# A change to a kernel

A Trainium2 kernel in raw Bass. Each change is traced through the code before it is run; then its result is given, and at the end why.

## The inputs

From the reference program:

~~~python
kernel_name = 'mk_flamingo_gated_d1_seqx_r8_7691e2'
~~~

The reference program's inputs, by name, type and shape:

~~~text
x: float32 [8, 56, 128]
ctx_1024: float32 [8, 1500, 128]
g_xattn: float32 [1]
g_ffn: float32 [1]
L0_xattn_w_q: float32 [128, 128]
L0_xattn_w_k: float32 [128, 128]
L0_xattn_w_v: float32 [128, 128]
L0_xattn_w_o: float32 [128, 128]
L0_ffn_gate_w: float32 [8, 128]
L0_ffn_gate_up_w: float32 [8, 1024, 128]
L0_ffn_down_w: float32 [8, 128, 512]
~~~

## The kernel

This version passes the check below. Parts that the changes do not touch are left out, as marked.

~~~python
from contextlib import ExitStack
import concourse.bass as bass
from concourse import mybir
B, TQ, D = 8, 56, 128
TK = 1500
H, HD = 16, 8
E, F = 8, 512
EPS = 1e-5
SCALE = HD ** -0.5
TOK = B * TQ
NR = 4
RT = TOK // NR
KT = -(-TK // 128)
LAST = TK - 128 * (KT - 1)
KPAD = 128 * KT
NCH = 3
CK = 512
PARTS = [(0, CK), (CK, TK - CK)]
G, GC = 4, 4 * TQ
NP, PC = 8, 2 * TQ
SC = H * TQ
VP = 17
VW = VP * (NP - 1) + 32
HP = NP // 2
MR = 96
# ... lines 26 to 36 stand in the diff
def chunk(n):
    return CK * n, min(CK, TK - CK * n)
def max_product(n, first):
    if first and n < HP:
# ... lines 41 to 44 left out
def flamingo_block(nc, x, ctxT, g_attn, g_ffn, wqT, wkT, wvT, woT, gwT, guT, dnT, out):
    f32, f32r = mybir.dt.float32, mybir.dt.float32r
    ALU, ACT, AX = mybir.AluOpType, mybir.ActivationFunctionType, mybir.AxisListType
    with ExitStack() as stack:
        def sb(name, shape, dt=f32):
            return stack.enter_context(nc.sbuf_tensor(name, shape, dt))
        def pb(name, shape):
            return stack.enter_context(nc.psum_tensor(name, shape, f32))
        def sem(name):
            return stack.enter_context(nc.semaphore(name))
        kx = sb("kx", [128, 4, 2, KPAD], f32r)
        qx = sb("qx", [128, 2, G, GC], f32r)
        q_parts = sb("q_parts", [MR, G, TOK], f32r)
        k_high = sb("k_high", [128, KPAD], f32r)
        k_low = sb("k_low", [128, KPAD], f32r)
# ... lines 60 to 66 stand in the diff
        part_max = sb("part_max", [PC, HP, NCH])
        neg_max = sb("neg_max", [PC, HP])
        neg_max_parts = sb("neg_max_parts", [PC, 2, HP], f32r)
        wq_sb, wk_sb, wv_sb = sb("wq_sb", [D, G, MR]), sb("wk_sb", [D, D]), sb("wv_sb", [D, D])
        wo_sb = sb("wo_sb", [128, 4, D])
        gw_sb = sb("gw_sb", [D, E])
# ... lines 73 to 76 left out
        xnT = sb("xnT", [D, TOK])
# ... lines 78 to 83 left out
        gates = sb("gates", [128, 2])
        tanh_g = sb("tanh_g", [128, 2])
        ident = sb("ident", [128, 128])
# ... lines 87 to 90 left out
        pair_mask = sb("pair_mask", [2 * HP, HP])
        scratch = sb("scratch", [128, 1])
        expert_sel = sb("expert_sel", [16, E, 128], f32r)
        expert_now = sb("expert_now", [16, 2, 128], f32r)
        before = sb("before", [RT, E, E])
# ... lines 96 to 101 left out
        combT = q_parts[0:16, 0, :]
# ... lines 103 to 109 left out
        hact_parts = kx_flat[:, 12 * F:12 * F + 2 * FT * TOK].rearrange("p (j s t) -> p j s t", j=FT, s=2)
        x_high = kx_flat[:, 12 * F + 2 * FT * TOK:12 * F + (2 * FT + 1) * TOK]
        x_low = kx_flat[:, 12 * F + (2 * FT + 1) * TOK:12 * F + (2 * FT + 2) * TOK]
        x_expert_high = k_high[:, 0:2 * TOK].rearrange("p (a t) -> p a t", a=2)
# ... lines 114 to 132 stand in the diff
        ctx_begun = [sem("ctx_begun0"), sem("ctx_begun1")]
        ctx_loaded = [sem("ctx_loaded0"), sem("ctx_loaded1")]
        kx_begun = [sem("kx_begun0"), sem("kx_begun1")]
        kx_loaded = [[sem(f"kx_loaded{u}{g}") for g in range(2)] for u in range(4)]
# ... lines 137 to 139 left out
        q_done, q_high_saved, q_low_saved = map(sem, ("q_done", "q_high_saved", "q_low_saved"))
        k_done, k_saved, k_low_saved = map(sem, ("k_done", "k_saved", "k_low_saved"))
        v_done, v_saved = map(sem, ("v_done", "v_saved"))
        kx_ones, ones_moved, qx_ready = map(sem, ("kx_ones", "ones_moved", "qx_ready"))
        scores_done, exp_done, pv_done = map(sem, ("scores_done", "exp_done", "pv_done"))
        max_done, max_taken = map(sem, ("max_done", "max_taken"))
        nm_step = sem("nm_step")
        o_saved, o_norm_ready = map(sem, ("o_saved", "o_norm_ready"))
        ln_step, tanh_ready = map(sem, ("ln_step", "tanh_ready"))
        wo_done, x1_ready = map(sem, ("wo_done", "x1_ready"))
        logits_done, logits_exp, router_step, comb_ready = map(sem, ("logits_done", "logits_exp", "router_step", "comb_ready"))
        combT_done, combT_saved = map(sem, ("combT_done", "combT_saved"))
# ... lines 152 to 157 left out
        def bc(ap, shape):
            return ap.to_broadcast(shape)
        def nxt(i, par, k):
            return i + (par + k) // 2, (par + k) % 2
        def batch(i, par):
            return 2 * i + par
        def unit(i, par, h):
            return 4 * i + 2 * par + h
        def ring(u, k):
            return RING0 + RING * u + k
        def ahead(i, par, h, k):
            i1, par1 = nxt(i, par, (h + k) // 2)
            return i1, par1, (h + k) % 2
# ... lines 171 to 182 left out
        def move_keys(eng, slot, h, g, part, landed):
            start, size = part
            for row, src in ((0, k_high), (1, k_low), (2, k_high)):
                r = 32 * (2 * h + g)
                eng.dma_start(kx[32 * row:32 * row + 32, slot, g, start:start + size].bitcast(f32),
                              src[r:r + 32, start:start + size].bitcast(f32)).then_inc(landed, 16)
        @block.sync
        def _(sp):
            def move_unit(par, h):
                for g in range(2):
                    move_keys(sp, 2 * par + h, h, g, (0, TK), kx_loaded[2 * par + h][g])
            def ones_rows(slot):
                ones = kx[MR:KR, 0, 0, :].bitcast(f32).unsqueeze(1)
                sp.dma_start(kx[MR:KR, slot, :, :].bitcast(f32), bc(ones, [KR - MR, 2, KPAD])).then_inc(ones_moved, 16)
            sp.dma_start(x_sb[:, :, :], x).then_inc(x_loaded, 16)
            sp.dma_start(wk_sb[:, :], wkT).then_inc(wk_loaded, 16)
            sp.dma_start(ctx_sb[:, 0, 0:CK], ctxT[0][:, 0:CK]).then_inc(ctx_begun[0], 16)
            sp.dma_start(ctx_sb[:, 0, CK:2 * CK], ctxT[0][:, CK:2 * CK]).then_inc(ctx_begun[1], 16)
            sp.dma_start(ctx_sb[:, 0, 2 * CK:TK], ctxT[0][:, 2 * CK:TK]).then_inc(ctx_loaded[0], 16)
            sp.dma_start(ctx_sb[:, 1, 0:TK], ctxT[1]).then_inc(ctx_loaded[1], 16)
            sp.wait_ge(k_low_saved, 1)
            for g in range(2):
                move_keys(sp, 0, 0, g, PARTS[0], kx_begun[g])
            sp.wait_ge(k_low_saved, NCH)
            for g in range(2):
# ... lines 208 to 213 stand in the diff
            sp.wait_ge(v_done, NCH)
            sp.dma_start(ctx_sb[:, 0, 0:TK], ctxT[2]).then_inc(ctx_loaded[0], 16)
            sp.wait_ge(k_low_saved, 2 * NCH)
            move_unit(1, 0)
            move_unit(1, 1)
            def body(i, par, ctx_next=True):
                b = batch(i, par)
                if ctx_next:
# ... lines 222 to 230 stand in the diff
                sp.dma_start(gu_sb[:, e, :], guT[:, e, :]).then_inc(ffn_loaded, 16)
                sp.dma_start(dn_sb[:, e, :, :], dnT[:, e, :, :]).then_inc(ffn_loaded, 16)
            with sp.Fori(0, 2) as i:
# ... lines 234 to 239 left out
            sp.wait_ge(out_ready, NR)
            sp.dma_start(out, out_sb[:, :, :]).then_inc(stored, 16)
            sp.wait_ge(stored, 16)
        @block.gpsimd
        def _(pool):
# ... lines 245 to 278 left out
            def stage(b, par, h):
                block_diagonal(nc.gpsimd, b, par, h).then_inc(qx_ready, 1)
            def k_rest(b, n):
                start, size = chunk(n)
                pool.wait_ge(k_saved, 2 * (NCH * b + n + 1))
                nc.gpsimd.tensor_tensor(k_low[:, start:start + size], k_full[:, start:start + size],
                                        k_high[:, start:start + size].bitcast(f32), ALU.subtract
                                        ).then_inc(k_low_saved, 1)
            pool.wait_ge(mask_ready, 1)
            pool.wait_ge(q_low_saved, G)
# ... lines 289 to 294 left out
            for s in range(2):
                for i in range(2):
                    for j in range(4):
# ... lines 298 to 304 stand in the diff
                nc.gpsimd.tensor_tensor(o_norm[:, i, 2 * h:2 * h + 2, par, :],
                                        o_sb[:, PC * h:PC * h + PC].rearrange(half, s=2),
                                        inv_den[:, PC * h:PC * h + PC].rearrange(half, s=2), ALU.mult
# ... lines 308 to 326 stand in the diff
            def weights_rest(kind, e, par, made):
                pool.wait_ge(weights_high, made)
# ... lines 329 to 331 left out
            def select(e, par):
                nc.gpsimd.tensor_copy(expert_now[:, par, :], expert_sel[:, e, :].bitcast(f32)).then_inc(select_ready, 1)
# ... lines 334 to 343 stand in the diff
            pool.wait_ge(var_ready, 3)
            nc.gpsimd.tensor_tensor(rstd[:, NR - 1:NR], var_eps[:, NR - 1:NR], minus_half[:, NR - 1:NR], ALU.pow
                                    ).then_inc(rstd_ready, 1)
            weights_rest(GATE, 2, 0, len(FIRST_WEIGHTS))
            def expert(i, par, split_gate=True):
                e = batch(i, par)
                pool.wait_ge(up_done, FT * e + 1)
# ... lines 351 to 363 left out
        def _(act):
            act.dma_start(wq_sb[:, :, :], wqT).then_inc(wq_loaded, 16)
            act.dma_start(wv_sb[:, :], wvT).then_inc(wv_loaded, 16)
            act.dma_start(gates[:, 0:1], g_attn.partition_broadcast(128)).then_inc(g_loaded, 16)
# ... lines 368 to 374 stand in the diff
                nc.scalar.activation(k_high[:, start:start + size], bank[:, 0:size], ACT.Copy
                                     ).then_inc(k_saved, 1 if whole else 2)
                if whole:
                    nc.scalar.activation(k_full[:, start:start + size], bank[:, 0:size], ACT.Copy).then_inc(k_saved, 1)
            def keys_moved(i, par):
                for h in range(2):
                    for g in range(2):
                        act.wait_ge(kx_loaded[2 * par + h][g], MOVES * (i + 1))
            def v_copy(b, par, n):
                act.wait_ge(v_done, 3 * b + n + 1)
# ... lines 385 to 399 stand in the diff
                act.wait_ge(q_done, g + 1)
                nc.scalar.activation(q_parts[:, g, :], q_banks[g][0:MR, 0:TOK], ACT.Copy).then_inc(q_high_saved, 1)
            k_copy(0, 0, score_ps[:, 0, :], whole=False)
            act.wait_ge(xT_done, 1)
            nc.scalar.activation(xnT[:, :], misc_ps[:, 0:TOK], ACT.Copy).then_inc(xT_saved, 1)
            k_copy(0, 1, score_ps[:, 1, :], whole=False)
            q_copy(0)
            q_copy(1)
# ... lines 408 to 468 stand in the diff
            nc.scalar.activation(xnT[:, OWN:TOK], xT_ps[:, OWN:TOK], ACT.Copy).then_inc(xT_saved, 1)
# ... lines 470 to 482 stand in the diff
                def next_gelu(j):
                    if gates:
                        gelu(e + 2, par, j)
                for j in range(FT):
                    act.wait_ge(hact_full, FT * e + j + 1)
                    nc.scalar.activation(hact_parts[:, j, 0, :], hact[:, j, :], ACT.Copy).then_inc(hact_high, 1)
# ... lines 489 to 509 left out
        def _(dve):
            ln = [0]
            def layer_norm(src, turn, first, end):
# ... lines 513 to 522 left out
                dve.wait_ge(rstd_ready, turn)
                for r in range(first, end):
                    nc.vector.tensor_scalar(xn[:, r, :], src[:, r, :], mean_var[:, r, 0:1], rstd[:, r:r + 1],
                                            ALU.subtract, ALU.mult).then_inc(xn_ready, 1)
            def attended(turn, first, end):
                for r in range(first, end):
                    dve.wait_ge(wo_done, turn - 1)
                    nc.vector.scalar_tensor_tensor(x1[:, r, :], token_banks[r][0:RT, :], tanh_g[0:RT, 0:1],
                                                   x_sb[:, r, :], ALU.mult, ALU.add).then_inc(x1_ready, 1)
                dve.wait_ge(x1_ready, end)
                layer_norm(x1, turn, first, end)
            def k_rest(b, n, bank):
                start, size = chunk(n)
                dve.wait_ge(k_saved, 2 * (NCH * b + n + 1))
# ... lines 537 to 548 stand in the diff
                dve.wait_ge(nm_step, 3 * v + 1)
                nc.vector.tensor_copy(neg_max_parts[:, 0, :], neg_max[:, :]).then_inc(nm_step, 1)
                dve.wait_ge(nm_step, 3 * v + 2)
# ... lines 552 to 571 stand in the diff
            nc.vector.memset(wo_sb[:, :, :], 0.0).then_inc(wo_cleared, 1)
# ... lines 573 to 577 left out
            def q_rest(g):
                dve.wait_ge(q_high_saved, g + 1)
                low = q_parts[64:MR, g, :]
                nc.vector.tensor_tensor(low, q_banks[g][64:MR, 0:TOK], low.bitcast(f32),
                                        ALU.subtract).then_inc(q_low_saved, 1)
# ... lines 583 to 586 left out
            k_rest(0, 2, score_ps[:, 2, :])
            dve.wait_ge(mask_ready, 1)
            dve.wait_ge(q_low_saved, 2)
            block_diagonal(nc.vector, 0, 0, 0).then_inc(qx_ready, 1)
# ... lines 591 to 617 stand in the diff
                attention(i, 1, 0)
                attention(i, 1, 1)
            attention(3, 0, 0)
# ... lines 621 to 628 stand in the diff
            nc.vector.memset(zeros.bitcast(f32), 0.0).then_inc(zeros_ready, 1)
            steps = [0]
            def serial(ins):
                steps[0] += 1
# ... lines 633 to 639 stand in the diff
            dve.wait_ge(logits_exp, 1)
            serial(nc.vector.tensor_reduce(row8[:, 1, :], pr[:, :, :], AX.X, ALU.add))
            serial(nc.vector.reciprocal(row8[:, 2, :], row8[:, 1, :]))
            serial(nc.vector.tensor_tensor(pr[:, :, :], pr[:, :, :], bc(row8[:, 2, :].unsqueeze(2), big), ALU.mult))
# ... lines 644 to 702 left out
            for r in range(NR):
                dve.wait_ge(yT_done, r + 1)
                nc.vector.scalar_tensor_tensor(out_sb[:, r, :], out_banks[r][0:RT, 0:D], tanh_g[0:RT, 1:2],
                                               x1[:, r, :], ALU.mult, ALU.add).then_inc(out_ready, 1)
        @block.tensor
        def _(pe):
            def k_project(b, par, n, bank):
                start, size = chunk(n)
                nc.tensor.matmul(bank[:, 0:size], wk_sb[:, :], ctx_sb[:, par, start:start + size],
                                 start=True, stop=True).then_inc(k_done, 1)
            def v_project(par, n):
                for k in range(4):
                    t = 4 * n + k
# ... lines 716 to 738 stand in the diff
                if n == 0:
# ... lines 740 to 791 stand in the diff
            pe.wait_ge(consts, 1)
            for r in range(NR):
                pe.wait_ge(xn_ready, r + 1)
                last = nc.tensor.matmul(misc_ps[:, RT * r:RT * r + RT], xn[:, r, :], ident[0:RT, 0:RT],
                                        start=True, stop=True)
            last.then_inc(xT_done, 1)
# ... lines 798 to 806 left out
            pe.wait_ge(ctx_loaded[0], 16)
# ... lines 808 to 811 left out
            v_project(0, 0)
            pe.wait_ge(q_low_saved, 2)
            for n in range(UM):
                if n < HP and n % 2 == 0:
# ... lines 816 to 883 stand in the diff
                        last = nc.tensor.matmul(token_banks[r][0:RT, :], o_norm[:, r, n, :, :].rearrange("p b c -> p (b c)"),
                                                wo_sb[:, n, :], start=(n == 0), stop=(n == 3))
                last.then_inc(wo_done, 1)
            def transpose_tokens(first, end, ready):
                for r in range(first, end):
                    pe.wait_ge(xn_ready, ready + r + 1)
# ... lines 890 to 923 stand in the diff
                nc.tensor.matmul(out, w_high, low, start=False, stop=False, skip_group_check=True)
# ... lines 925 to 927 left out
            def gate(par, j):
                product3(gate_banks[j % 2][:, 0:TOK], *parts(GATE, par, j), x_high, x_low).then_inc(gate_done, 1)
            def spread_weight(e, par):
                pe.wait_ge(select_ready, e + 1)
                nc.tensor.matmul(max_ps[:, par, 0:TOK], expert_now[:, par, :], combT, start=True, stop=True
                                 ).then_inc(bc_done, 1)
            pe.wait_ge(x_split, 1)
            for n in range(2 * FT):
# ... lines 936 to 942 stand in the diff
                if n % FT == 0:
                    pe.wait_ge(weights_low, n // FT + 1)
# ... lines 945 to 947 left out
            pe.wait_ge(combT_saved, 1)
# ... lines 949 to 951 left out
            def expert(i, par, gates=True, more=True):
                e = batch(i, par)
                def up(j):
                    if j >= NB:
                        pe.wait_ge(hact_full, FT * e + j - NB + 1)
                    product3(up_banks[j % NB][:, 0:TOK], *parts(UP, par, j), x_expert_high[:, par, :],
                             x_expert_low[:, par, :]).then_inc(up_done, 1)
                def next_gate(j):
                    if gates:
                        pe.wait_ge(gelu_ready, FT * (e + 2) + j - 1)
# ... lines 962 to 1017 left out
~~~

## The check

Each version is built for the chip and then run in the instruction-level simulator with its race detector on. The run must end, and the outputs must be finite and agree with the reference within bounds. A version can fail by a data race, a semaphore race, a deadlock, NaN or inf, wrong values, a read of memory that it has not written, or a refusal by the build. The simulator fills memory that was never written with NaN and refuses most reads of bytes that still belong to an earlier tile.

## Change 1, to the kernel above

~~~diff
--- before.py
+++ after.py
@@ -26,11 +26,15 @@
 KR = MR + 2 * HP
 MOVES = 16 * 3
 NU = 2 * B
-PAIRS = KT // 2
-TRIOS = KT // 4
+RUN = 4
+RUNS = KT // RUN
+FIRST_EXP = 3
+FIRST_NORM = 3
 UM = NCH * HP
-RING = UM + 2
-RING0 = UM + 6
+AHEAD = UM // 2
+RING = UM + 3
+RING0 = UM + AHEAD + 3
+TAIL = 7
 NB = 3
 FT = F // 128
 OWN = (NR - 1) * RT
@@ -60,7 +64,7 @@
         k_full = sb("k_full", [128, KPAD])
         ctx_sb = sb("ctx_sb", [128, 2, KPAD])
         v_sb = sb("v_sb", [128, 2, KT, VW])
-        probs = sb("probs", [128, 4, 2, SC // 2])
+        probs = sb("probs", [128, 8, GC * 2])
         o_sb = sb("o_sb", [128, 2 * PC])
         o_norm = sb("o_norm", [128, NR, 4, 2, TQ])
         inv_den = sb("inv_den", [128, 2 * PC])
@@ -114,19 +118,19 @@
         x_expert_low = k_low[:, 0:2 * TOK].rearrange("p (a t) -> p a t", a=2)
         zeros = k_high[:, 2 * TOK:2 * TOK + 128]
         x_expert = k_full[:, 0:TOK]
-        hact = probs[:, 0:2, :, :].rearrange("p a b t -> p (a b) t")
+        hact = probs[:, 0:FT, :]
         gelu_sb = v_sb[:, :, :, :].rearrange("k a t c -> k (a t c)")[:, 0:2 * FT * TOK].rearrange(
             "p (a j t) -> p a j t", a=2, j=FT)
         yT = o_flat[:, 2 * TOK:3 * TOK]
-        score_ps = pb("score_ps", [128, 4, 512])
-        max_ps = pb("max_ps", [128, 2, 512])
+        score_ps = pb("score_ps", [128, 3, 512])
+        max_ps = pb("max_ps", [128, 3, 512])
         o_ps = pb("o_ps", [128, 512])
         misc_ps = pb("misc_ps", [128, 512])
-        q_banks = [max_ps[:, 0, :], max_ps[:, 1, :], score_ps[:, 3, :], o_ps[:, :]]
+        q_banks = [max_ps[:, 0, :], max_ps[:, 1, :], max_ps[:, 2, :], o_ps[:, :]]
         token_banks = [misc_ps[:, D * r:D * r + D] for r in range(NR)]
-        xT_ps = max_ps[:, 0, :]
+        xT_ps = max_ps[:, 1, :]
         gate_banks = [score_ps[:, 0, :], score_ps[:, 1, :]]
-        up_banks = [score_ps[:, 2, :], misc_ps[:, :], score_ps[:, 3, :]]
+        up_banks = [score_ps[:, 2, :], misc_ps[:, :], max_ps[:, 2, :]]
         out_banks = gate_banks + up_banks[0:2]
         x_loaded, wo_loaded, ffn_loaded, g_loaded = map(sem, ("x_loaded", "wo_loaded", "ffn_loaded", "g_loaded"))
         wk_loaded, wq_loaded, wv_loaded = map(sem, ("wk_loaded", "wq_loaded", "wv_loaded"))
@@ -208,6 +212,7 @@
                 move_keys(sp, 0, 0, g, PARTS[1], kx_loaded[0][g])
             sp.wait_ge(kx_ones, 1)
             sp.dma_start(kx[MR:KR, 0, 1, :].bitcast(f32), kx[MR:KR, 0, 0, :].bitcast(f32)).then_inc(ones_moved, 16)
+            move_unit(0, 1)
             ones_rows(1)
             ones_rows(2)
             ones_rows(3)
@@ -222,9 +227,9 @@
                     sp.wait_ge(v_done, NCH * (b + 2))
                     sp.dma_start(ctx_sb[:, 1 - par, 0:TK], ctxT[b + 3]).then_inc(ctx_loaded[1 - par], 16)
                 sp.wait_ge(k_low_saved, NCH * (b + 3))
-                sp.wait_ge(scores_done, PAIRS * (2 * b + 1))
+                sp.wait_ge(scores_done, KT * (2 * b + 1))
                 move_unit(par, 0)
-                sp.wait_ge(scores_done, PAIRS * (2 * b + 2))
+                sp.wait_ge(scores_done, KT * (2 * b + 2))
                 move_unit(par, 1)
                 load_expert(b)
             def load_expert(e):
@@ -298,7 +303,7 @@
                         h = 2 * (4 * s + j) + i
                         r = 32 * j + HD * i
                         pool.dma_start(wo_sb[r:r + HD, 2 * s + i, :], woT[HD * h:HD * h + HD, :]).then_inc(wo_loaded, 16)
-            def normalise(i, par, h, turn=RING - 1):
+            def normalise(i, par, h, turn=RING + RUN):
                 u = unit(i, par, h)
                 half = "p (s c) -> p s c"
                 pool.wait_ge(max_taken, ring(u, turn) + 1)
@@ -308,19 +313,19 @@
                                         ).then_inc(o_norm_ready, 1)
             def body(i, par):
                 b = batch(i, par)
-                pool.wait_ge(scores_done, PAIRS * 2 * b + 1)
+                pool.wait_ge(scores_done, KT * 2 * b + 1)
                 stage(b + 1, 1 - par, 1)
                 k_rest(b + 2, 0)
+                pool.wait_ge(scores_done, KT * (2 * b + 1))
+                stage(b + 2, par, 0)
+                k_rest(b + 2, 1)
                 normalise(i, par, 0)
-                k_rest(b + 2, 1)
                 k_rest(b + 2, 2)
-                pool.wait_ge(scores_done, PAIRS * (2 * b + 1))
-                stage(b + 2, par, 0)
                 normalise(i, par, 1)
             with pool.Fori(0, B // 2 - 1) as i:
                 body(i, 0)
                 body(i, 1)
-            pool.wait_ge(scores_done, PAIRS * (NU - 4) + 1)
+            pool.wait_ge(scores_done, KT * (NU - 4) + 1)
             stage(B - 1, 1, 1)
             normalise(3, 0, 0)
             normalise(3, 0, 1)
@@ -334,10 +339,10 @@
             pool.wait_ge(var_ready, 2)
             nc.gpsimd.tensor_tensor(rstd[:, 0:NR - 1], var_eps[:, 0:NR - 1], minus_half[:, 0:NR - 1], ALU.pow
                                     ).then_inc(rstd_ready, 1)
-            normalise(3, 1, 0, 8)
+            normalise(3, 1, 0, TAIL + 1)
             for made, (kind, e) in enumerate(FIRST_WEIGHTS[:-1]):
                 if made == 2:
-                    normalise(3, 1, 1, 9 - RING)
+                    normalise(3, 1, 1, TAIL + 2 - RING)
                 weights_rest(kind, e, e % 2, made + 1)
             pool.wait_ge(select_all, 1)
             select(0, 0)
@@ -368,7 +373,7 @@
             act.dma_start(gates[:, 1:2], g_ffn.partition_broadcast(128)).then_inc(g_loaded, 16)
             act.dma_start(gw_sb[:, :], gwT).then_inc(ffn_loaded, 16)
             act.wait_ge(scratch_ready, 1)
-            nc.scalar.activation(scratch[:, :], scratch[:, :], ACT.Exp).then_inc(exp_done, 1)
+            nc.scalar.activation(scratch[:, :], scratch[:, :], ACT.Exp).then_inc(exp_done, FIRST_EXP)
             def k_copy(b, n, bank, whole=True):
                 start, size = chunk(n)
                 act.wait_ge(k_done, NCH * b + n + 1)
@@ -385,15 +390,14 @@
                 dst = v_sb[:, par, 4 * n:4 * n + 4, 0:VP * NP].rearrange("k t (p c) -> k t p c", p=NP)[:, :, :, 0:16]
                 src = misc_ps[:, :].rearrange("k (t p c) -> k t p c", t=4, p=NP)
                 nc.scalar.activation(dst, src, ACT.Copy).then_inc(v_saved, 1)
-            def exp_pair(i, par, h, k):
-                act.wait_ge(scores_done, PAIRS * unit(i, par, h) + k + 1)
-                slot, bank = (PAIRS * h + k) % 4, 2 * (k % 2)
-                nc.scalar.activation(probs[:, slot, :, :], score_ps[:, bank:bank + 2, 0:SC // 2],
+            def exp_tile(i, par, h, t):
+                act.wait_ge(scores_done, KT * unit(i, par, h) + t + 1)
+                nc.scalar.activation(probs[:, (KT * h + t) % 8, :], score_ps[:, t % 3, 0:SC // 2],
                                      ACT.Exp, scale=SCALE).then_inc(exp_done, 1)
             def o_copy(i, par, h):
                 u = unit(i, par, h)
-                act.wait_ge(o_norm_ready, u + 1)
-                act.wait_ge(pv_done, TRIOS * (u + 1))
+                act.wait_ge(o_norm_ready, u + FIRST_NORM - 1)
+                act.wait_ge(pv_done, RUNS * (u + 1))
                 nc.scalar.activation(o_sb[:, PC * h:PC * h + PC], o_ps[:, PC * h:PC * h + PC], ACT.Copy
                                      ).then_inc(o_saved, 1)
             def q_copy(g):
@@ -408,61 +412,52 @@
             k_copy(0, 2, score_ps[:, 2, :], whole=False)
             q_copy(2)
             q_copy(3)
-            act.wait_ge(k_low_saved, NCH)
-            for g in range(2):
-                move_keys(act, 1, 1, g, (0, TK), kx_loaded[1][g])
-            act.wait_ge(g_loaded, 32)
-            nc.scalar.activation(tanh_g[:, :], gates[:, :], ACT.Tanh).then_inc(tanh_ready, 1)
             act.wait_ge(cleared, 2)
             for n in range(NCH):
                 v_copy(0, 0, n)
+            act.wait_ge(g_loaded, 32)
+            nc.scalar.activation(tanh_g[:, :], gates[:, :], ACT.Tanh).then_inc(tanh_ready, 1)
             keys_moved(0, 0)
-            k_copy(1, 0, score_ps[:, 2, :])
-            k_copy(1, 1, score_ps[:, 3, :])
-            k_copy(1, 2, misc_ps)
-            exp_pair(0, 0, 0, 0)
+            for n in range(NCH):
+                k_copy(1, n, score_ps[:, n, :])
             v_copy(1, 1, 0)
-            def evacuate(i, par, h, n):
-                if h == 0:
-                    v_copy(batch(i, par) + 1, 1 - par, n)
-                    return
-                if n == 0:
-                    keys_moved(*nxt(i, par, 1))
-                k_copy(batch(i, par) + 2, n, misc_ps)
-            def attention(i, par, h, jobs=True, job_next=True, last=False):
-                exp_pair(i, par, h, 1)
-                exp_pair(i, par, h, 2)
-                if jobs:
-                    evacuate(i, par, h, 1)
-                exp_pair(i, par, h, 3)
-                exp_pair(i, par, h, 4)
-                exp_pair(i, par, h, 5)
-                if jobs:
-                    evacuate(i, par, h, 2)
+            def evacuate(i, par, h, c):
+                b = batch(i, par)
+                if h == 0 and c < 2:
+                    v_copy(b + 1, 1 - par, 1 + c)
+                elif h == 1 and c == 2:
+                    act.wait_ge(pv_done, RUNS * (2 * b + 1) + 1)
+                    v_copy(b + 2, par, 0)
+                else:
+                    if h == 0:
+                        keys_moved(*nxt(i, par, 1))
+                    k_copy(b + 2, (c + 1) % NCH, misc_ps)
+            def attention(i, par, h, jobs=(0, 1, 2), last=False):
+                for c in range(RUNS):
+                    for t in range(RUN * c, RUN * c + RUN):
+                        exp_tile(i, par, h, t)
+                    if c in jobs:
+                        evacuate(i, par, h, c)
                 if last:
                     act.wait_ge(xT_done, 2)
                     nc.scalar.activation(xnT[:, 0:OWN], xT_ps[:, 0:OWN], ACT.Copy).then_inc(xT_saved, 1)
                 o_copy(i, par, h)
-                if not last:
-                    exp_pair(*ahead(i, par, h, 1), 0)
-                if job_next:
-                    evacuate(*ahead(i, par, h, 1), 0)
             with act.Fori(0, B // 2 - 1) as i:
                 attention(i, 0, 0)
                 attention(i, 0, 1)
                 attention(i, 1, 0)
                 attention(i, 1, 1)
-            attention(3, 0, 0, job_next=False)
-            attention(3, 0, 1, jobs=False, job_next=False)
-            attention(3, 1, 0, jobs=False, job_next=False)
-            attention(3, 1, 1, jobs=False, job_next=False, last=True)
+            attention(3, 0, 0, jobs=(0, 1))
+            attention(3, 0, 1, jobs=())
+            attention(3, 1, 0, jobs=())
+            attention(3, 1, 1, jobs=(), last=True)
             def weights_copy(kind, e, par):
                 nc.scalar.activation(weight_parts[:, kind, par, 0, :], weights_of(kind, e), ACT.Copy).then_inc(weights_high, 1)
             def gelu(e, par, j):
                 act.wait_ge(gate_done, FT * e + j + 1)
                 nc.scalar.activation(gelu_sb[:, par, j, :], gate_banks[j % 2][:, 0:TOK], ACT.Gelu).then_inc(gelu_ready, 1)
             act.wait_ge(ffn_loaded, 16 * (1 + 2 * E))
-            act.wait_ge(scores_done, PAIRS * NU)
+            act.wait_ge(scores_done, KT * NU)
             for kind, e in FIRST_WEIGHTS[:-1]:
                 weights_copy(kind, e, e % 2)
             act.wait_ge(xT_done, 3)
@@ -470,13 +465,13 @@
             nc.scalar.activation(x_high, xT_ps[:, 0:TOK], ACT.Copy).then_inc(xT_saved, 1)
             act.wait_ge(router_step, 2)
             nc.scalar.activation(pr[:, :, :], logits[:, :, :], ACT.Exp).then_inc(logits_exp, 1)
-            act.wait_ge(pv_done, TRIOS * NU)
+            act.wait_ge(pv_done, RUNS * NU)
             for n in range(2 * FT):
                 if n == FT:
                     weights_copy(GATE, 2, 0)
                 if n == 2 * FT - 2:
                     act.wait_ge(combT_done, 1)
-                    nc.scalar.activation(combT, score_ps[0:16, 3, 0:TOK], ACT.Copy).then_inc(combT_saved, 1)
+                    nc.scalar.activation(combT, max_ps[0:16, 2, 0:TOK], ACT.Copy).then_inc(combT_saved, 1)
                 gelu(n // FT, n // FT, n % FT)
             def expert(i, par, split_gate=True, gates=True, more=True):
                 e = batch(i, par)
@@ -537,12 +532,12 @@
                 nc.vector.tensor_tensor(k_low[:, start:start + size], bank[:, 0:size],
                                         k_high[:, start:start + size].bitcast(f32), ALU.subtract
                                         ).then_inc(k_low_saved, 1)
-            def take_max(turn, bank, n, first=False):
+            def take_max(turn, bank, n, first=False, turns=1):
                 p, c = max_product(n, first)
                 size = chunk(c)[1]
                 dve.wait_ge(max_done, turn + 1)
                 nc.vector.reduce_max(part_max[:, p, c:c + 1], max_ps[0:PC, bank, 0:size],
-                                     AX.X).then_inc(max_taken, 1)
+                                     AX.X).then_inc(max_taken, turns)
             def negate_max(v, taken):
                 dve.wait_ge(max_taken, taken)
                 nc.vector.tensor_reduce(neg_max[:, :], part_max[:, :, :], AX.X, ALU.max, negate=True).then_inc(nm_step, 1)
@@ -552,20 +547,20 @@
                 nc.vector.tensor_tensor(neg_max_parts[:, 1, :], neg_max[:, :], neg_max_parts[:, 0, :].bitcast(f32),
                                         ALU.subtract).then_inc(nm_step, 1)
                 dve.wait_ge(nm_step, 3 * v + 3)
-            def max_rows(turn, bank, par, h):
+            def max_rows(turn, bank, par, h, turns=1):
                 dve.wait_ge(max_done, turn + 1)
                 dst = qx[MR:KR, par, 2 * h:2 * h + 2, :].rearrange("r g (p c) -> r (g p) c", p=2)
                 full = [2 * HP, HP, PC]
                 nc.vector.tensor_tensor(dst, bc(max_ps[0:2 * HP, bank, 0:PC].unsqueeze(1), full),
-                                        bc(pair_mask[:, :].unsqueeze(2), full), ALU.mult).then_inc(max_taken, 1)
-            def invert(i, par, h, turn, bank):
-                u = unit(i, par, h)
-                dve.wait_ge(o_norm_ready, u + 1)
+                                        bc(pair_mask[:, :].unsqueeze(2), full), ALU.mult).then_inc(max_taken, turns)
+            def invert(u, h, turn, bank):
+                dve.wait_ge(o_norm_ready, u + FIRST_NORM - 1)
                 dve.wait_ge(max_done, turn + 1)
                 nc.vector.reciprocal(inv_den[:, PC * h:PC * h + PC], max_ps[:, bank, 0:PC]).then_inc(max_taken, 1)
             nc.vector.memset(scratch[:, :], 0.0).then_inc(scratch_ready, 1)
             nc.vector.memset(ctx_sb[:, 0, TK:KPAD], 0.0).then_inc(o_norm_ready, 1)
-            nc.vector.memset(ctx_sb[:, 1, TK:KPAD], 0.0).then_inc(o_norm_ready, 1)
+            nc.vector.memset(ctx_sb[:, 1, TK:KPAD], 0.0).then_inc(o_norm_ready, FIRST_NORM - 1)
+            nc.vector.memset(o_sb[:, PC:2 * PC], 1.0).then_inc(o_saved, 1)
             values = v_sb[:, :, :, 0:VP * NP].rearrange("k a t (p c) -> k (a t) p c", p=NP)
             nc.vector.memset(values[:, :, :, VP - 1:VP], 1.0).then_inc(cleared, 1)
             nc.vector.memset(v_sb[:, :, :, VP * NP:VW], 1.0).then_inc(cleared, 1)
@@ -591,27 +586,30 @@
             q_rest(2)
             q_rest(3)
             for n in range(UM):
-                take_max(n, n % 2, n, first=True)
+                take_max(n, n % 3, n, first=True)
             negate_max(0, UM)
             take_max(UM, 0, 0)
-            max_rows(UM + 1, 1, 0, 0)
-            for n in range(1, 5):
-                take_max(UM + 1 + n, (n + 1) % 2, n)
+            take_max(UM + 1, 1, 1)
+            max_rows(UM + 2, 2, 0, 0)
+            for n in range(2, AHEAD):
+                take_max(UM + 1 + n, (1 + n) % 3, n, turns=3 if n == AHEAD - 1 else 1)
             nc.vector.tensor_copy(expert_sel[:, :, :], bc(row_mask[:, :].unsqueeze(2), [16, E, 128])).then_inc(select_all, 1)
             def attention(i, par, h, after=True):
                 u = unit(i, par, h)
-                for n in range(5, UM):
-                    take_max(ring(u, n - 5), (n - 5) % 2, n)
-                negate_max(u + 1, ring(u, UM - 5))
+                for n in range(RUN):
+                    take_max(ring(u, n), n % 3, AHEAD + n)
+                invert(u - 1, 1 - h, ring(u, RUN), RUN % 3)
+                for n in (5, 6):
+                    take_max(ring(u, n), n % 3, AHEAD + n - 1)
+                negate_max(u + 1, ring(u, 7))
                 if after:
-                    take_max(ring(u, 7), 1, 0)
-                turn = 8 if after else 7
-                max_rows(ring(u, turn), turn % 2, *ahead(i, par, h, 1)[1:])
-                if after:
-                    for n in range(1, 5):
-                        take_max(ring(u, 8 + n), n % 2, n)
-                turn = RING - 1 if after else 8
-                invert(i, par, h, ring(u, turn), turn % 2)
+                    for n in (7, 8):
+                        take_max(ring(u, n), n % 3, n - 7)
+                    max_rows(ring(u, 9), 0, *ahead(i, par, h, 1)[1:], turns=2)
+                    for n in range(11, RING):
+                        take_max(ring(u, n), n % 3, n - 9)
+                else:
+                    max_rows(ring(u, TAIL), TAIL % 3, *ahead(i, par, h, 1)[1:])
             with dve.Fori(0, B // 2 - 1) as i:
                 attention(i, 0, 0)
                 attention(i, 0, 1)
@@ -621,8 +619,9 @@
             attention(3, 0, 1)
             attention(3, 1, 0, after=False)
             dve.wait_ge(tanh_ready, 1)
+            invert(NU - 2, 0, ring(NU - 2, TAIL + 1), (TAIL + 1) % 3)
             attended(2, 0, NR - 1)
-            invert(3, 1, 1, ring(NU - 2, 9), 1)
+            invert(NU - 1, 1, ring(NU - 2, TAIL + 2), (TAIL + 2) % 3)
             attended(3, NR - 1, NR)
             dve.wait_ge(xT_saved, 4)
             nc.vector.tensor_tensor(x_low, xnT[:, :], x_high.bitcast(f32), ALU.subtract).then_inc(x_split, 1)
@@ -633,7 +632,7 @@
                 ins.then_inc(router_step, 1)
                 dve.wait_ge(router_step, steps[0])
             dve.wait_ge(logits_done, NR)
-            raw = max_ps[0:RT, 1, 0:NR * E].rearrange("t (r e) -> t r e", r=NR)
+            raw = max_ps[0:RT, 2, 0:NR * E].rearrange("t (r e) -> t r e", r=NR)
             big = [RT, NR, E]
             serial(nc.vector.reduce_max(row8[:, 0, :], raw, AX.X))
             serial(nc.vector.tensor_tensor(logits[:, :, :], raw, bc(row8[:, 0, :].unsqueeze(2), big), ALU.subtract))
@@ -716,23 +715,19 @@
                     last = nc.tensor.matmul(misc_ps[:, 128 * k:128 * k + 128], ctx_sb[:, par, 128 * t:128 * t + 128],
                                             wv_sb[:, :], start=True, stop=True)
                 last.then_inc(v_done, 1)
-            def scores(i, par, h, k, rows=0):
-                u = unit(i, par, h)
-                if k == 0:
+            def scores(i, par, h, t, rows=0):
+                if t == 0:
                     pe.wait_ge(max_taken, rows)
-                for t in (2 * k, 2 * k + 1):
-                    m = 128 if t < KT - 1 else LAST
-                    for g in range(2):
-                        last = nc.tensor.matmul(score_ps[0:m, t % 4, GC * g:GC * g + GC],
-                                                kx[0:KR, 2 * par + h, g, 128 * t:128 * t + m],
-                                                qx[0:KR, par, 2 * h + g, :], start=True, stop=True)
+                pe.wait_ge(exp_done, KT * unit(i, par, h) + t + FIRST_EXP - 2)
+                m = 128 if t < KT - 1 else LAST
+                for g in range(2):
+                    last = nc.tensor.matmul(score_ps[0:m, t % 3, GC * g:GC * g + GC],
+                                            kx[0:KR, 2 * par + h, g, 128 * t:128 * t + m],
+                                            qx[0:KR, par, 2 * h + g, :], start=True, stop=True)
                 last.then_inc(scores_done, 1)
-            def scores_next(i, par, h, k):
-                pe.wait_ge(exp_done, PAIRS * unit(i, par, h) + k)
-                scores(i, par, h, k)
             def next_bank(turn):
-                pe.wait_ge(max_taken, turn - 1)
-            def max_scores(i, par, h, n, turn, bank, first=False):
+                pe.wait_ge(max_taken, turn - 2)
+            def max_scores(i, par, h, n, turn, bank, first=False, turns=1):
                 v, slot = unit(i, par, h), 2 * par + h
                 p, c = max_product(n, first)
                 start, size = chunk(c)
@@ -740,52 +735,51 @@
                     pe.wait_ge(qx_ready, v + 1)
                 if not first and n % 6 == 0:
                     pe.wait_ge(kx_loaded[slot][n // 6], MOVES * (i + 1))
-                if not first or n >= 2:
+                if not first or n >= 3:
                     next_bank(turn)
                 nc.tensor.matmul(max_ps[0:PC, bank, 0:size], qx[0:MR, par, 2 * h + p // 2, PC * (p % 2):PC * (p % 2) + PC],
                                  kx[0:MR, slot, p // 2, start:start + size], start=True, stop=True
-                                 ).then_inc(max_done, 1)
+                                 ).then_inc(max_done, turns)
             def attend(i, par, h, q):
                 u = unit(i, par, h)
                 if q == 0 and h == 0:
                     pe.wait_ge(v_saved, NCH * (batch(i, par) + 1))
-                pe.wait_ge(exp_done, PAIRS * u + 2 * q + 3)
-                for t in range(4 * q, 4 * q + 4):
+                pe.wait_ge(exp_done, KT * u + RUN * (q + 1) + FIRST_EXP)
+                for t in range(RUN * q, RUN * q + RUN):
                     m = 128 if t < KT - 1 else LAST
                     for j in range(HP):
                         p = HP * h + j
                         last = nc.tensor.matmul(o_ps[32 * j:32 * j + 32, PC * h:PC * h + PC],
                                                 v_sb[0:m, par, t, VP * p:VP * p + 32],
-                                                probs[0:m, (PAIRS * h + t // 2) % 4, t % 2, PC * j:PC * j + PC],
+                                                probs[0:m, (KT * h + t) % 8, PC * j:PC * j + PC],
                                                 start=(t == 0), stop=(t == KT - 1), skip_group_check=True)
                 last.then_inc(pv_done, 1)
-            def transpose_max(v, turn, bank):
+            def transpose_max(v, turn, bank, turns=1):
                 pe.wait_ge(nm_step, 3 * (v + 1))
                 next_bank(turn)
                 nc.tensor.matmul(max_ps[0:2 * HP, bank, 0:PC],
                                  neg_max_parts[:, :, :].bitcast(f32).rearrange("t a p -> t (a p)"),
-                                 ident[0:PC, 0:PC], start=True, stop=True).then_inc(max_done, 1)
-            def denominators(i, par, h, turn, bank):
-                u = unit(i, par, h)
-                pe.wait_ge(o_saved, u + 1)
+                                 ident[0:PC, 0:PC], start=True, stop=True).then_inc(max_done, turns)
+            def denominators(u, h, turn, bank):
+                pe.wait_ge(o_saved, u + 2)
                 next_bank(turn)
                 nc.tensor.matmul(max_ps[:, bank, 0:PC], den_sel[:, :], o_sb[:, PC * h:PC * h + PC], start=True, stop=True
                                  ).then_inc(max_done, 1)
-            def project(i, par, h, n):
+            def project(i, par, h, c):
                 b = batch(i, par)
-                if h == 0:
-                    if n == 0:
-                        pe.wait_ge(k_saved, 2 * NCH * (b + 2))
+                if h == 0 and c < 2:
+                    pe.wait_ge(v_saved, NCH * (b + 1) + 1 + c)
+                    v_project(1 - par, 1 + c)
+                elif h == 1 and c == 2:
+                    pe.wait_ge(k_saved, 2 * NCH * (b + 3))
+                    v_project(par, 0)
+                else:
+                    if h == 0:
+                        pe.wait_ge(ctx_loaded[par], 16 * (i + 2))
+                        pe.wait_ge(v_saved, NCH * (b + 2))
                     else:
-                        pe.wait_ge(v_saved, NCH * (b + 1) + n)
-                    v_project(1 - par, n)
-                    return
-                if n == 0:
-                    pe.wait_ge(ctx_loaded[par], 16 * (i + 2))
-                    pe.wait_ge(v_saved, NCH * (b + 2))
-                else:
-                    pe.wait_ge(k_saved, 2 * (NCH * (b + 2) + n))
-                k_project(b + 2, par, n, misc_ps)
+                        pe.wait_ge(k_saved, 2 * (NCH * (b + 2) + 1 + c))
+                    k_project(b + 2, par, (c + 1) % NCH, misc_ps)
             pe.wait_ge(wk_loaded, 16)
             pe.wait_ge(ctx_begun[0], 16)
             k_project(0, 0, 0, score_ps[:, 0, :])
@@ -816,68 +810,67 @@
                     pe.wait_ge(kx_begun[n // 2], MOVES)
                 if n >= HP and n % 4 == 0:
                     pe.wait_ge(kx_loaded[0][n // 8], MOVES)
-                max_scores(0, 0, 0, n, n, n % 2, first=True)
-                if n in (2, 4):
-                    pe.wait_ge(v_saved, n // 2)
-                    v_project(0, n // 2)
-                if n in (7, 8, 9):
-                    if n == 7:
+                if n == 2:
+                    pe.wait_ge(q_low_saved, G)
+                max_scores(0, 0, 0, n, n, n % 3, first=True)
+                if n in (5, 7):
+                    pe.wait_ge(v_saved, (n - 3) // 2)
+                    v_project(0, (n - 3) // 2)
+                if n >= 9:
+                    if n == 9:
                         pe.wait_ge(ctx_loaded[1], 16)
                         pe.wait_ge(k_low_saved, NCH)
-                        pe.wait_ge(q_low_saved, G)
-                    if n == 9:
-                        pe.wait_ge(v_saved, NCH)
-                    k_project(1, 1, n - 7, [score_ps[:, 2, :], score_ps[:, 3, :], misc_ps][n - 7])
+                    k_project(1, 1, n - 9, score_ps[:, n - 9, :])
             max_scores(0, 0, 1, 0, UM, 0)
-            transpose_max(0, UM + 1, 1)
-            max_scores(0, 0, 1, 1, UM + 2, 0)
-            max_scores(0, 0, 1, 2, UM + 3, 1)
+            max_scores(0, 0, 1, 1, UM + 1, 1)
+            pe.wait_ge(v_saved, NCH)
+            v_project(1, 0)
+            transpose_max(0, UM + 2, 2)
+            for n in range(2, AHEAD):
+                max_scores(0, 0, 1, n, UM + 1 + n, (1 + n) % 3, turns=3 if n == AHEAD - 1 else 1)
+            pe.wait_ge(k_saved, 4 * NCH)
             pe.wait_ge(ones_moved, 64)
-            scores(0, 0, 0, 0, UM + 2)
-            max_scores(0, 0, 1, 3, UM + 4, 0)
-            project(0, 0, 0, 0)
-            max_scores(0, 0, 1, 4, UM + 5, 1)
-            def attention(i, par, h, jobs=True, job_next=True, after=True, middle=None):
+            def attention(i, par, h, rows, jobs=(0, 1, 2), after=True):
                 u = unit(i, par, h)
                 u1, u2 = ahead(i, par, h, 1), ahead(i, par, h, 2)
-                def next_max(n):
-                    max_scores(*u1, n, ring(u, n - 5), (n - 5) % 2)
-                def later_max(n):
-                    turn = 7 if n == 0 else 8 + n
+                def next_max(n, turn):
+                    max_scores(*u1, n, ring(u, turn), turn % 3)
+                def later_max(n, turn):
                     if after:
-                        max_scores(*u2, n, ring(u, turn), turn % 2)
-                scores_next(i, par, h, 1)
-                next_max(5)
-                scores_next(i, par, h, 2)
-                next_max(6)
-                if jobs:
-                    project(i, par, h, 1)
-                next_max(7)
-                scores_next(i, par, h, 3)
-                next_max(8)
+                        max_scores(*u2, n, ring(u, turn), turn % 3)
+                def job(c):
+                    if c in jobs:
+                        project(i, par, h, c)
+                scores(i, par, h, 0, rows)
+                next_max(6, 0)
+                scores(i, par, h, 1)
+                next_max(7, 1)
+                scores(i, par, h, 2)
+                next_max(8, 2)
+                scores(i, par, h, 3)
+                next_max(9, 3)
+                denominators(u - 1, 1 - h, ring(u, RUN), RUN % 3)
+                job(0)
                 attend(i, par, h, 0)
-                next_max(9)
-                scores_next(i, par, h, 4)
-                next_max(10)
+                scores(i, par, h, 4)
+                next_max(10, 5)
+                scores(i, par, h, 5)
+                next_max(11, 6)
+                scores(i, par, h, 6)
+                later_max(0, 7)
+                scores(i, par, h, 7)
+                later_max(1, 8)
+                job(1)
+                if after:
+                    transpose_max(u + 1, ring(u, 9), 0, turns=2)
+                else:
+                    transpose_max(u + 1, ring(u, TAIL), TAIL % 3)
                 attend(i, par, h, 1)
-                next_max(11)
-                scores_next(i, par, h, 5)
-                later_max(0)
-                if jobs:
-                    project(i, par, h, 2)
-                turn = 8 if after else 7
-                transpose_max(u + 1, ring(u, turn), turn % 2)
-                later_max(1)
+                for t in range(2 * RUN, KT):
+                    scores(i, par, h, t)
+                    later_max(t - 6, t + 3)
+                job(2)
                 attend(i, par, h, 2)
-                later_max(2)
-                pe.wait_ge(exp_done, PAIRS * u + PAIRS)
-                scores(*u1, 0, ring(u, turn) + 1)
-                later_max(3)
-                if job_next:
-                    project(*u1, 0)
-                later_max(4)
-                turn = RING - 1 if after else 8
-                denominators(i, par, h, ring(u, turn), turn % 2)
             def project_out(first, end):
                 for r in range(first, end):
                     for n in range(4):
@@ -890,34 +883,37 @@
                     last = nc.tensor.matmul(xT_ps[:, RT * r:RT * r + RT], xn[:, r, :], ident[0:RT, 0:RT],
                                             start=True, stop=True)
                 last.then_inc(xT_done, 1)
+            def rows_of(i, par, h):
+                return ring(unit(i, par, h) - 1, 9) + 1
             with pe.Fori(0, B // 2 - 1) as i:
-                attention(i, 0, 0)
-                attention(i, 0, 1)
-                attention(i, 1, 0)
-                attention(i, 1, 1)
-            attention(3, 0, 0, job_next=False)
-            attention(3, 0, 1, jobs=False, job_next=False)
+                for par in range(2):
+                    for h in range(2):
+                        attention(i, par, h, rows_of(i, par, h))
+            attention(3, 0, 0, rows_of(3, 0, 0), jobs=(0, 1))
+            attention(3, 0, 1, rows_of(3, 0, 1), jobs=())
             pe.wait_ge(v_saved, NCH * B)
             pe.wait_ge(wo_loaded, 16 * H)
-            pe.wait_ge(o_norm_ready, 2 + 2 * (B - 2))
+            pe.wait_ge(o_norm_ready, FIRST_NORM + 2 * (B - 2))
             project_out(0, NR - 1)
-            attention(3, 1, 0, jobs=False, job_next=False, after=False)
-            for k in range(1, PAIRS):
-                scores_next(3, 1, 1, k)
-                if k == 3:
-                    attend(3, 1, 1, 0)
-            pe.wait_ge(max_taken, ring(NU - 2, 9))
-            transpose_tokens(0, NR - 1, NR)
-            attend(3, 1, 1, 1)
+            attention(3, 1, 0, rows_of(3, 1, 0), jobs=(), after=False)
+            for t in range(RUN):
+                scores(3, 1, 1, t, ring(NU - 2, TAIL) + 1)
+            denominators(NU - 2, 0, ring(NU - 2, TAIL + 1), (TAIL + 1) % 3)
+            attend(3, 1, 1, 0)
+            for t in range(RUN, KT):
+                scores(3, 1, 1, t)
+                if t == 2 * RUN - 1:
+                    transpose_tokens(0, NR - 1, NR)
+                    attend(3, 1, 1, 1)
             attend(3, 1, 1, 2)
-            denominators(3, 1, 1, ring(NU - 2, 9), 1)
-            pe.wait_ge(o_norm_ready, 2 + NU)
+            denominators(NU - 1, 1, ring(NU - 2, TAIL + 2), (TAIL + 2) % 3)
+            pe.wait_ge(o_norm_ready, FIRST_NORM + NU)
             project_out(NR - 1, NR)
             transpose_tokens(NR - 1, NR, NR)
             pe.wait_ge(xT_saved, 3)
             pe.wait_ge(ffn_loaded, 16 * (1 + 2 * E))
             for r in range(NR):
-                nc.tensor.matmul(max_ps[0:RT, 1, E * r:E * r + E], xnT[:, RT * r:RT * r + RT], gw_sb[:, :],
+                nc.tensor.matmul(max_ps[0:RT, 2, E * r:E * r + E], xnT[:, RT * r:RT * r + RT], gw_sb[:, :],
                                  start=True, stop=True).then_inc(logits_done, 1)
             def product3(out, w_high, w_low, high, low, start=True, stop=True):
                 nc.tensor.matmul(out, w_high, high, start=start, stop=False, skip_group_check=True)
@@ -936,7 +932,7 @@
                 if n == 2 * FT - 2:
                     pe.wait_ge(comb_ready, 1)
                     for r in range(NR):
-                        last = nc.tensor.matmul(score_ps[0:16, 3, RT * r:RT * r + RT],
+                        last = nc.tensor.matmul(max_ps[0:16, 2, RT * r:RT * r + RT],
                                                 comb_parts[:, r, :, :].bitcast(f32).rearrange("t a e -> t (a e)"),
                                                 ident[0:RT, 0:RT], start=True, stop=True)
                     last.then_inc(combT_done, 1)
~~~

### Trace

1. The diff in order.
- Constants: RUN=4, RUNS=3, AHEAD=6, RING=15, RING0=21, TAIL=7, FIRST_EXP=FIRST_NORM=3.
- `probs` becomes 8 slots of 448, and `hact` follows it.
- `score_ps` goes to 3 banks and `max_ps` to 3. `q_banks[2]`, `xT_ps` and `up_banks[2]` move.
- SP: `move_unit(0, 1)` arrives from ACT; scores_done now counts tiles.
- Pool: order inside `body`, and the `normalise` turns.
- ACT: `exp_tile`, `o_copy` wait, `evacuate` schedule, combT source bank.
- DVE: `turns`, `invert(u, ...)` one unit late, a memset of `o_sb`, the turn schedule, logits bank.
- PE: per-tile `scores`, `next_bank(turn - 2)`, late `denominators`, `project`, prelude, tail, logits and combT banks.

2. Space. `probs` was 4·2·448 floats and is 8·448, so SBUF is unchanged. PSUM is 3+3+1+1 = 8 banks, the whole 16 KiB. A score tile is 448 fp32, inside one bank.

3. Prelude turns. Turns 0..11 use banks n%3; 12 is bank 0, 13 bank 1, the transpose is 14 in bank 2, and n=2..5 use turns 15..18 in banks 0,1,2,0. The last one increments max_done and max_taken by 3, so both reach 21 = RING0. `next_bank` waits max_taken >= turn-2, which means turn-3 (same bank) was taken. Turn 21 waits for 19; the value is 18 until turn 18 is read, then 21. Sound.

4. Steady turns. RING=15 and RING0=21 are multiples of 3, so the bank is turn%3. PE issues next_max 6..9 on 0..3, denominators on 4, next_max 10, 11 on 5, 6, later_max 0, 1 on 7, 8, the transpose on 9 with +2, and later_max 2..5 on 11..14. DVE takes 6..9, invert on 4, elements 10 and 11, `negate_max` at 7, elements 0 and 1, `max_rows` on 9 with +2, then n-9 = 2..5. Same order and banks. Turn 12 reuses bank 0 and waits for relative 10; the count jumps 9 to 11 only when `max_rows` finishes. `part_max` is rewritten only after the nm_step waits.

5. Does the double increment skip a needed value? `scores` waits ring(u-1,9)+1, relative 10, reached only by that jump. For unit 0 it is 16; the value passes 15 after `max_rows` and 16 after turn 15. Closed.

6. Score banks. Tile T waits exp_done >= T+1. The warm-up gives 3 and tile T-3 gives T+1, so bank reuse is ordered. Tiles 0..2 reuse banks read by `k_copy(1, n)`; `pe.wait_ge(k_saved, 4 * NCH)` is 12, and batch 0 gave 6, batch 1 another 6. Tile 11 writes 92 rows of bank 2, and `exp_tile` reads 128; the other rows hold tile 8, written and finite, and `attend` reads only 0:m.

7. Probability slots. Tile T uses T%8 (12h+t, and 24 is a multiple of 8). Tile 8 overwrites tile 0; scores(8) follows attend 0 and 1 on PE. The Trainium skill states that matmuls complete in program order, so scores_done for tile 8 implies those reads are finished. Tile 12 reuses tile 4's slot and tile 16 reuses tile 8's; attend 1 and 2 precede them.

8. The dummy denominator. At unit 0, `denominators(-1, 1, ...)` waits o_saved >= 1. The DVE memset writes `o_sb[:, PC:2 * PC]` and gives that 1. Could ACT's o_copy(0) meet it instead? o_copy(0) needs pv_done 3, from attends issued after this wait. No. o_copy(1) overwrites that half after pv_done 6, later still. The reciprocal lands in half 1 of `inv_den`, which normalise(0) does not read. `den_sel` is made in omitted lines; a real denominator uses the same product, so a column of zeros would already give inf.

9. Normalise counts. invert(v) waits v+2 = 3 + (v-1), so normalise(v-2) is done. o_copy(u) waits u+2, so normalise(u-2) has read the half. normalise(u) waits ring(u,19)+1 = ring(u+1,4)+1, exactly the late invert. The second memset now adds 2, reaching 3; an unseen wait for 2 would still need it.

10. `misc_ps` chain from batch 0: v(1,0) after v_saved 3; v(1,1) after 4; v(1,2) after 5; k(2,0) after 6; k(2,1) after k_saved 14; k(2,2) after 16; v(2,0) after 18; v(2,1) after v_saved 7. ACT evacuates in the same order, each after tile 4c+3, and PE issues job c after scores(4c+3). No cycle. `v_copy(b + 2, par, 0)` overwrites tiles 0..3 of a slot in use; its wait RUNS(2b+1)+1 covers the first run of unit 2b+1, the last reader. The next chunks follow o_copy, hence all runs.

11. Context and keys. SP reloads slot 1-par after v_done 3(b+2), all of v(b+1); k(b+1) is earlier on PE. ACT's `keys_moved` before k(b+2,0) needs batch b+1's moves, which need k_low_saved 3(b+2) and scores_done 24b, both already reachable in unit 2b. `move_unit(0, 1)` follows k_low_saved 3 and gives kx_loaded[1] its 48. Part 0 of slot 0 is covered through kx_begun, waited on PE before k(1).

12. Pool. stage of unit 2b+3 follows scores_done 24b+1 (unit 2b-1 finished with that qx slot) and is needed in unit 2b+1. stage of 2b+4 follows unit 2b, needed in 2b+2. k_rest(b+2,1) and (b+2,2) wait on unit 2b+1 jobs 0 and 1, neither depending on a later Pool instruction. normalise(2b) before k_rest(b+2,2) waits for turn 4 of unit 2b+1, which needs only normalise(2b-2). No cycle.

13. Q banks. `q_banks[2]` is `max_ps` bank 2, first rewritten at n=2. The new q_low_saved >= G there covers ACT's and DVE's reads, since q_rest waits for q_high_saved. DVE does q_rest(2), (3) before any take. Whether the omitted q matmuls precede the loop cannot be read; the old wait at n=7 needed them before that point, and ACT's q_copy(2), (3) come before v_copy(0,0), which the old n=2 wait needed, so q_done 4 was already due by then.

14. Tail. Unit 14 ends at turn 7, bank 1. Denominators 14 and 15 use turns 8 (bank 2) and 9 (bank 0). normalise uses ring(14,8)+1, and ring(15,-6)+1 = ring(14,9)+1. `xT_ps` in bank 1 follows the rows wait ring(14,7)+1. xn needs project_out and DVE after invert(14), whose o_saved 16 precedes exp of unit 15; nothing there waits for the transpose. project_out waits 15 = 3+12 units, then 19.

15. Late banks. Logits in bank 2 follow invert(14); combT in bank 2 follows comb_ready, after DVE's router reads; up bank 2 follows `pe.wait_ge(combT_saved, 1)`. ACT reads bank 1 meanwhile. The Trainium skill makes two engines on one bank and quadrant an error; here the banks differ or a semaphore orders them.

16. Forecast: no fault found. The riskiest access is the early rewrite of `v_sb` chunk 0 during unit 2b+1, closed by `act.wait_ge(pv_done, RUNS * (2 * b + 1) + 1)`. Residual risk lies in omitted lines that might touch the old banks.

Verdict before the run: it passes the check (chance of passing: 87 in 100).

### Result

The version passed the check.

## Why change 1 passed

A near version failed with a data race:

~~~text
PsumBankConflict: PSUM bank conflict (core 0): PE WRITE(max_ps) and the earlier Activation READ(max_ps) both use PSUM bank 5, partitions 0-31, and nothing orders them: the earlier instruction is Activation instruction #13 and engine PE is only synchronized with Activation instructions through #12.
Prior Instruction I-674 : ACT Activation wait:S[q_done]>=3 out=[dt.float32r@q_parts_set+896:[[1792, 96], [1, 448]]] in=[dt.float32@max_ps_set+1024:[[1536, 96], [1, 448]], 0, 1, 0] func=ActivationFunctionType.Copy  update:S[q_high_saved]++1
[cut]
~~~

From that version to this one:

~~~diff
--- before.py
+++ after.py
@@ -811,4 +811,6 @@
                 if n >= HP and n % 4 == 0:
                     pe.wait_ge(kx_loaded[0][n // 8], MOVES)
+                if n == 2:
+                    pe.wait_ge(q_low_saved, G)
                 max_scores(0, 0, 0, n, n, n % 3, first=True)
                 if n in (5, 7):
@@ -820,5 +822,4 @@
                         pe.wait_ge(k_low_saved, NCH)
                     k_project(1, 1, n - 9, score_ps[:, n - 9, :])
-            pe.wait_ge(q_low_saved, G)
             max_scores(0, 0, 1, 0, UM, 0)
             max_scores(0, 0, 1, 1, UM + 1, 1)
~~~

The move of `q_banks[2]` from `score_ps[:, 3, :]` to `max_ps[:, 2, :]` puts the third query product in a bank that the first maxima now cycle through. With `n % 3`, the product at n=2 is the first to rewrite that bank, and `if not first or n >= 3:` gives it no `next_bank` wait. The earlier `pe.wait_ge(q_low_saved, 2)` covers only q_copy(0), q_copy(1) and the matching `q_rest` reads. What holds is `if n == 2: pe.wait_ge(q_low_saved, G)`. With G=4, the fourth increment follows `q_rest(3)`, which waits for `q_high_saved` 4, so ACT's and DVE's reads of the bank have finished.

The near version had that wait only after the loop. Its message names ACT #13, waiting `q_done` >= 3 and reading `max_ps_set+1024`, which is bank 2 of `max_ps` (PSUM bank 5). PE was synchronized only through #12. In ACT's order that is the key copy `k_copy(0, 2, ...)` just before `q_copy(2)`. The wait for 2 reaches only `q_copy(1)`; the `qx_ready` wait at n=0 reaches #12, because DVE runs `k_rest(0, 2, ...)` before its first `block_diagonal`. The excerpt does not print the PE write, but in the printed code the n=2 product is the first write to that bank after the query product.

The message supplies the deciding rule: accesses by two engines to one PSUM bank and partitions must be ordered. The Trainium skill's PSUM page agrees, by bank and quadrant. Before the change the maxima used only banks 0 and 1, covered by the wait for 2.

On a chip. No chip run of this version is shown, and a pass in the simulator leaves that open.

The trace in hindsight. The forecast was right. Step 13 decided it: it names the n=2 rewrite and the new wait that covers both ACT's and DVE's reads. Step 16 ranks the early `v_sb` rewrite as riskiest; that access is also closed by its printed wait, while the near run failed at step 13's place. Step 8 rested on the unseen setup of `den_sel`, step 9 left open an unseen wait on `o_norm_ready`, and step 13 inferred the place of the omitted query matmuls from the old waits. The pass settles these for the checker: no inf was reported, and no cycle or race appeared.

To carry over. When a PSUM bank rotation grows from two to three and a setup product moves into the added bank, find the first rotating write to that bank. Check that a wait before it covers every engine's read of the setup product, not only the reads of the first two banks.
